# A change to a kernel

A Trainium2 kernel in raw Bass. Each change is traced through the code before it is run; then its result is given, and at the end why.

## The inputs

From the reference program:

~~~python
kernel_name = 'mk_recurrent_d1_jaxref_r8_2c53a2'
~~~

The reference program's inputs, by name, type and shape:

~~~text
L0_attn_x: float32 [1, 2048, 128]
L0_attn_Wv: float32 [128, 128]
L0_attn_Wk: float32 [128, 128]
L0_attn_Wq: float32 [128, 128]
L0_attn_Wo: float32 [128, 128]
L0_attn_bo: float32 [128]
L0_ffn_Wqkv: float32 [6, 128, 3072]
L0_ffn_q_scale: float32 [6, 64]
L0_ffn_k_scale: float32 [6, 64]
L0_ffn_Wo: float32 [6, 1024, 128]
L0_ffn_ln_g: float32 [6, 128]
L0_ffn_ln_b: float32 [6, 128]
L0_ffn_W1: float32 [6, 128, 682]
L0_ffn_b1: float32 [6, 682]
L0_ffn_W2: float32 [6, 341, 128]
L0_ffn_b2: float32 [6, 128]
~~~

## The kernel

This version passes the check below. Parts that the changes do not touch are left out, as marked.

~~~python
from contextlib import ExitStack
import numpy as np
import concourse.bass as bass
from concourse import mybir
F32 = mybir.dt.float32
F32R = mybir.dt.float32r
BF16 = mybir.dt.bfloat16
ALU = mybir.AluOpType
ACT = mybir.ActivationFunctionType
AX = mybir.AxisListType
P = 128
SEQ = 2048
DIM = 128
TILES = SEQ // P
BANK = 512
GH = 16
# ... lines 17 to 25 stand in the diff
HD = 64
PAIRS = NH // 2
WIN = 32
NWIN = P // WIN
KEYS = 2 * WIN
INNER = NH * HD
FF = int(DIM * 4 * 2 / 3)
FFT = 3
FFL = FF - (FFT - 1) * P
# ... lines 35 to 37 left out
def need(eng, sem, value):
    if not isinstance(value, int) or value > 0:
        eng.wait_ge(sem, value)
def layer_of(n):
    l = n // TILES if isinstance(n, int) else (n >> 4)
    return l if isinstance(n, int) else l.with_bounds(min_val=0, max_val=DEPTH - 1)
def build(nc, x, wv, wk, wq, wo, bo, lqkv, lqs, lks, lwo, lg, lb, lw1, lb1, lw2, lb2,
          rope, carry_scale, mask, eye, out):
    scratch = nc.dram_tensor("split_operands", [4, DIM, SEQ], F32, kind="Internal").ap()
    max_scratch = nc.dram_tensor("maxima", [2, TILES, P], F32, kind="Internal").ap()
    persistent = ExitStack()
    def keep(name, shape, dt=F32):
        return persistent.enter_context(nc.sbuf_tensor(name, shape, dt))
    with persistent:
        ident = keep("ident", [P, P])
        X = keep("X", [P, 1 + SEQ])
        att = keep("att", [P, SEQ])
        with ExitStack() as ctx:
            vtok = ctx.enter_context(nc.sbuf_tensor("vtok", [P, TILES, DIM], F32))
            otok = ctx.enter_context(nc.sbuf_tensor("otok", [P, TILES, DIM], F32))
# ... lines 58 to 64 left out
def stage_a(nc, x, wq, wk, wv, wo, bo, eye, scratch, ident, X, vtok, wout, bout):
    with ExitStack() as ctx:
        def sb(name, shape, dt=F32):
            return ctx.enter_context(nc.sbuf_tensor(name, shape, dt))
        def sem(name):
            return ctx.enter_context(nc.semaphore(name))
        xin = sb("xin", [P, TILES, DIM])
        xc = sb("xc", [P, TILES, DIM])
        sq = sb("sq", [P, TILES, DIM])
# ... lines 74 to 78 left out
        ps = ctx.enter_context(nc.psum_tensor("psA", [P, 8, BANK], F32))
# ... lines 80 to 101 left out
        def _(dve):
# ... lines 103 to 114 left out
            dve.reciprocal(rstd[:], std[:]).then_inc(v_rstd, 1)
            dve.wait_ge(v_rstd, 2)
            dve.tensor_tensor(xc[:], xc[:], rstd[:].unsqueeze(2).broadcast_to([P, TILES, DIM]),
                              ALU.mult).then_inc(v_xn, 1)
            for m in range(8):
# ... lines 120 to 122 left out
                dve.tensor_copy(hi, ps[:, m, :]).then_inc(v_hi, 1)
                dve.wait_ge(v_hi, m + 1)
                dve.tensor_tensor(lo, ps[:, m, :], hi.bitcast(F32), ALU.subtract).then_inc(v_lo, 1)
        @block.scalar
        def _(act):
            act.wait_ge(v_xc, 1)
            act.activation(sq[:], xc[:], ACT.Square).then_inc(a_sq, 1)
            act.wait_ge(v_rstd, 1)
            act.activation(std[:], rstd[:], ACT.Sqrt).then_inc(a_std, 1)
            for c in range(4):
                act.wait_ge(p_xt, c + 1)
                act.activation(X[:, 1 + c * BANK:1 + (c + 1) * BANK], ps[:, c, :], ACT.Copy).then_inc(a_xt, 1)
            for c in range(4):
                act.wait_ge(p_v, c + 1)
                act.activation(vtok[:, 4 * c:4 * c + 4, :], ps[:, c, :].rearrange("p (t d) -> p t d", t=4),
                               ACT.Copy).then_inc(a_v, 1)
        @block.tensor
        def _(pe):
            pe.wait_ge(cst_in, 48)
            pe.wait_ge(v_xn, 1)
            for t in range(TILES):
                last = pe.transpose(ps[:, t // 4, t % 4 * P:(t % 4 + 1) * P], xc[:, t, :], ident[:])
                if t % 4 == 3:
                    last.then_inc(p_xt, 1)
            pe.wait_ge(w_in, 48)
            pe.wait_ge(a_xt, 4)
            for m in range(8):
                n, c = m // 4, m % 4
                pe.matmul(ps[:, m, :], w[:, n, :], X[:, 1 + c * BANK:1 + (c + 1) * BANK],
                          start=True, stop=True).then_inc(p_qk, 1)
            for t in range(TILES):
                if t % 4 == 0:
                    pe.wait_ge(v_lo, t // 4 + 1)
                last = pe.matmul(ps[:, t // 4, t % 4 * P:(t % 4 + 1) * P], X[:, 1 + t * P:1 + (t + 1) * P],
# ... lines 157 to 164 stand in the diff
            return ctx.enter_context(nc.sbuf_tensor(name, shape, dt))
        def pb(name, shape):
            return ctx.enter_context(nc.psum_tensor(name, shape, F32))
        def sem(name):
            return ctx.enter_context(nc.semaphore(name))
        qs = sb("qs", [P, GBUF, SEQ], F32R)
        ks = sb("ks", [P, GBUF, SEQ], F32R)
        zero2 = sb("zero2", [2, SEQ], F32R)
        vs = sb("vs", [P, 2, TILES, VCOL])
        prob = sb("prob", [P, PSLOTS, SEQ])
        part = sb("part", [P, 2, TILES, 4])
        nmax = sb("nmax", [P, TILES])
        nmax_hi = sb("nmax_hi", [TILES, P], F32R)
# ... lines 178 to 194 stand in the diff
            for w in range(WARM):
                step(w, w, 0)
            with eng.Fori(0, 3) as g:
                for k in range(WARM, WARM + 4 * TILES):
                    step(g * (4 * TILES) + k, k, g)
            for w in range(WARM + 12 * TILES, TOTAL):
                step(w, w, 0)
        @block.sync
        def _(sp):
            def load(h, b):
                rows = bass.ds(h * GD, GD)
                for r, (qn, kn) in enumerate(((0, 2), (0, 3), (1, 2), (1, 3))):
# ... lines 207 to 214 stand in the diff
                sp.dma_start(qs[SPLIT:SPLIT + 2, b, :].bitcast(F32),
                             max_scratch.rearrange("r t q -> r (t q)")).then_inc(max_rows, 16)
            sp.wait_ge(g_init, 3)
# ... lines 218 to 234 stand in the diff
            pool.memset(zero2[:].bitcast(F32), 0.0).then_inc(g_init, 1)
            pool.memset(vs[:], 0.0).then_inc(g_init, 1)
            pool.wait_ge(g_init, 2)
            pool.memset(vs[:, :, :, GD:GD + 1], 1.0).then_inc(g_init, 1)
            pool.wait_ge(g_init, 3)
            def values(h, b):
                pool.tensor_copy(vs[:, b, :, 0:GD], vtok[:, :, bass.ds(h * GD, GD)]).then_inc(g_vs, 1)
            values(0, 0)
# ... lines 243 to 249 stand in the diff
            for b in range(GBUF):
                dve.memset(qs[:, b, :].bitcast(F32), 0.0)
# ... lines 252 to 309 stand in the diff
            walk(act, step)
            save_o(GH - 1, True)
# ... lines 312 to 338 stand in the diff
                if t == 0 and half == 0:
                    pe.wait_ge(max_rows, (w // TILES + 1) * 16)
                if k > 0:
                    pe.wait_ge(a_exp, w * 2 + half - 1)
                for cc in range(2):
                    last = pe.matmul(ps_exp[:, half, cc * BANK:(cc + 1) * BANK], ks[:, b, t * P:(t + 1) * P],
                                     qs[:, b, (2 * half + cc) * BANK:(2 * half + cc + 1) * BANK],
# ... lines 346 to 386 stand in the diff
            return ctx.enter_context(nc.semaphore(name))
        ot = ctx.enter_context(nc.sbuf_tensor("ot", [P, SEQ], F32))
        ps = ctx.enter_context(nc.psum_tensor("psC", [P, 8, BANK], F32))
        p_t, a_t, p_w, v_w = sem("p_t"), sem("a_t"), sem("p_w"), sem("v_w")
        block = ctx.enter_context(nc.Block())
        @block.tensor
        def _(pe):
            for t in range(TILES):
                last = pe.transpose(ps[:, t // 4, t % 4 * P:(t % 4 + 1) * P], otok[:, t, :], ident[:])
                if t % 4 == 3:
                    last.then_inc(p_t, 1)
            for c in range(4):
                pe.wait_ge(a_t, c + 1)
                pe.matmul(ps[:, 4 + c, :], wout[:], ot[:, c * BANK:(c + 1) * BANK],
                          start=True, stop=True).then_inc(p_w, 1)
        @block.scalar
        def _(act):
            for c in range(4):
                act.wait_ge(p_t, c + 1)
                act.activation(ot[:, c * BANK:(c + 1) * BANK], ps[:, c, :], ACT.Copy).then_inc(a_t, 1)
        @block.vector
        def _(dve):
            for c in range(4):
                dve.wait_ge(p_w, c + 1)
                dve.tensor_scalar(att[:, c * BANK:(c + 1) * BANK], ps[:, 4 + c, :], bout[:, 0:1], None,
                                  ALU.add).then_inc(v_w, 1)
            dve.wait_ge(v_w, 4)
def stage_d(nc, lqkv, lqs, lks, lwo, lg, lb, lw1, lb1, lw2, lb2, rope, carry_scale, mask, ident, X):
    with ExitStack() as ctx:
        def sb(name, shape, dt=F32):
            return ctx.enter_context(nc.sbuf_tensor(name, shape, dt))
        def sem(name):
            return ctx.enter_context(nc.semaphore(name))
        wqkv = sb("wqkv", [P, 2, 3 * INNER])
        wo_sb = sb("wo_sb", [P, PAIRS, DIM])
        w1_sb = sb("w1_sb", [P, 2, FFT * P])
# ... lines 423 to 442 left out
        sq = sb("sqD", [P, 2, INNER])
# ... lines 444 to 452 left out
        shifted = sb("shifted", [P, NH * KEYS])
        prob = sb("probD", [P, NH * KEYS])
        den = sb("den", [P, NH])
        rden = sb("rdenD", [P, NH])
        pT = sb("pT", [P, PAIRS, P])
        on = sb("on", [P, INNER])
# ... lines 459 to 464 left out
        yn = sb("yn", [P, P])
        gate = sb("gate", [P, FFT, P])
        hid = sb("hid", [P, FFT, P])
        big = [ctx.enter_context(nc.psum_tensor(f"big{n}", [P, 2 * BANK], F32)) for n in range(3)]
        small = [ctx.enter_context(nc.psum_tensor(f"small{n}", [P, BANK], F32)) for n in range(2)]
        par, cst = sem("par"), sem("cst")
        w_qkv, w_o, w_1, w_2, vmoved = sem("w_qkv"), sem("w_o"), sem("w_1"), sem("w_2"), sem("vmoved")
        g_memset, v_memset, v_cst = sem("g_memset"), sem("v_memset"), sem("v_cst")
        (p_tq, p_tk, p_ot, p_q, p_mu, p_k, p_wo, p_v, p_var, p_pt, p_gate, p_a, p_s, p_pv, p_w2) = (
            sem(f"p_{n}") for n in ("tq", "tk", "otD", "q", "mu", "k", "wo", "vD", "var", "pt", "gate", "a", "s",
                                    "pvD", "w2"))
        (a_carry, a_qT, a_kT, a_oT, a_sqq, a_sqk, a_v, a_norm, a_std, a_pT, a_gelu, a_exp) = (
            sem(f"a_{n}") for n in ("carry", "qT", "kT", "oT", "sqq", "sqk", "vD", "norm", "stdD", "pT", "gelu", "expD"))
# ... lines 478 to 481 left out
        (g_addq, g_mulq, g_addk, g_mulk, g_xs, g_tab, g_ys) = (
            sem(f"g_{n}") for n in ("addq", "mulq", "addk", "mulk", "xs", "tab", "ys"))
        block = ctx.enter_context(nc.Block())
        NPAR, NQKV, NO, N1, N2, NVM = 15 * DEPTH, 5, 2, 2, FFT, 10
# ... lines 486 to 492 left out
        def on_tile(i, lag):
            n = i - lag
            return None if isinstance(n, int) and not 0 <= n < STEPS else n
        def upto(value):
            return min(value, STEPS) if isinstance(value, int) else value
        @block.sync
        def _(sp):
            def load_qkv(l):
                whole = wqkv[:, bass.ds(l & 1, 1), :].rearrange("f o d -> f (o d)")
                for part in range(2):
                    src = lqkv[l, :, part * INNER:(part + 1) * INNER].rearrange("f (s p d) -> f s p d", s=2, d=HD)
# ... lines 504 to 507 left out
            def load_o(l):
                src = lwo[l].rearrange("(s p d) n -> s d p n", s=2, d=HD)
# ... lines 510 to 518 left out
            def move_v(n, r, first=False):
# ... lines 520 to 526 left out
                for s in range(2):
                    half = slice(s * PAIRS * HD, (s + 1) * PAIRS * HD)
# ... lines 529 to 570 left out
        def _(pool):
# ... lines 572 to 587 left out
            def prepare(n, before):
# ... lines 589 to 592 left out
                src = rope_sb[:, bass.ds(t, 1), :, :].rearrange("p o k d -> p (o k) d")
                fac = scales[:, bass.ds(l, 1), :, :].rearrange("p o k d -> p (o k) d")
                pool.tensor_tensor(tab[:], src, fac, ALU.mult).then_inc(g_tab, 1)
            def step(i):
# ... lines 597 to 602 left out
                if (n := on_tile(i, 0)) is not None:
                    pool.wait_ge(v_rk, n + 1)
                    for part, (add, turned, mul) in enumerate(((g_addq, p_tq, g_mulq), (g_addk, p_tk, g_mulk))):
                        pool.wait_ge(add, n + 1)
                        need(pool, turned, n)
                        pool.tensor_tensor(rotn[:, part].rearrange("p (h d) -> p h d", d=HD),
                                           rot[:, part].rearrange("p (h d) -> p h d", d=HD),
                                           rnorm[:, part].unsqueeze(2).broadcast_to([P, NH, HD]),
                                           ALU.mult).then_inc(mul, 1)
                if (n := on_tile(i, 3)) is not None:
                    pool.wait_ge(v_y, n + 1)
# ... lines 614 to 623 left out
        def _(dve):
            dve.memset(b1col[:], 0.0).then_inc(v_memset, 1)
            dve.memset(w1_sb[:], 0.0).then_inc(v_memset, 1)
# ... lines 627 to 632 left out
            dve.tensor_copy(ident_b[:], ident[:]).then_inc(v_cst, 1)
            dve.wait_ge(par, NPAR * 16)
            dve.wait_ge(g_memset, 3)
            def rotate(part, ps):
                x3 = ps[:].rearrange("p (h d) -> p h d", d=HD)
                r1 = rot[:, part].rearrange("p (h d) -> p h d", d=HD)
                r2 = rot2[:, part].rearrange("p (h d) -> p h d", d=HD)
                half = HD // 2
                dve.tensor_tensor(r1, x3, tab[:, 2 * part].unsqueeze(1).broadcast_to([P, NH, HD]), ALU.mult)
                for a, b in ((0, half), (half, 0)):
                    last = dve.tensor_tensor(r2[:, :, a:a + half], x3[:, :, b:b + half],
                                             tab[:, 2 * part + 1, a:a + half].unsqueeze(1)
                                             .broadcast_to([P, NH, half]), ALU.mult)
                return last
            def sum_squares(part, n, squares, s_sum):
                dve.wait_ge(squares, n + 1)
# ... lines 649 to 660 stand in the diff
                    dve.wait_ge(v_yc, n + 1)
                    need(dve, p_var, n)
                    dve.tensor_tensor(ysq[:], yc[:], yc[:], ALU.mult).then_inc(v_ysq, 1)
                if (n := on_tile(i, 0)) is not None:
                    dve.wait_ge(a_sqq, n + 1)
                    dve.wait_ge(g_tab, n + 1)
                    need(dve, g_mulq, n)
                    rotate(0, big[0]).then_inc(v_q, 1)
                if (n := on_tile(i, 5)) is not None:
                    l = layer_of(n)
                    dve.wait_ge(p_w2, n + 1)
                    cols = bass.ds((n & (TILES - 1)) * P + 1, P)
                    dve.scalar_tensor_tensor(out=X[:, cols], in0=small[0][:, 0:P], scalar=b2col[:, bass.ds(l, 1)],
                                             in1=Y[:, cols], op0=ALU.add, op1=ALU.add).then_inc(v_x, 1)
                if (n := on_tile(i, 0)) is not None:
                    dve.wait_ge(a_sqk, n + 1)
                    need(dve, g_mulk, n)
                    rotate(1, big[1]).then_inc(v_k, 1)
                    sum_squares(0, n, a_sqq, v_ssq)
                    sum_squares(1, n, a_sqk, v_ssk)
# ... lines 681 to 686 stand in the diff
                    dve.tensor_tensor(Y[:, cols], small[0][:, 0:P], X[:, cols], ALU.add).then_inc(v_y, 1)
                if (n := on_tile(i, 0)) is not None:
                    dve.wait_ge(a_norm, n + 1)
                    need(dve, g_mulk, n)
                    dve.reciprocal(rnorm[:], norm[:]).then_inc(v_rk, 1)
                if (n := on_tile(i, 4)) is not None:
                    l = layer_of(n)
                    dve.wait_ge(a_std, n + 1)
                    dve.reciprocal(rstd[:], std[:]).then_inc(v_rstd, 1)
                    dve.wait_ge(v_rstd, n + 1)
                    dve.scalar_tensor_tensor(out=yn0[:], in0=yc[:], scalar=-1.0, in1=rstd[:], op0=ALU.mult,
                                             op1=ALU.mult).then_inc(v_yn0, 1)
                    dve.wait_ge(v_yn0, n + 1)
                    need(dve, p_a, n)
                    dve.tensor_scalar(yn[:], yn0[:], gcol[:, bass.ds(l, 1)], bcol[:, bass.ds(l, 1)], ALU.mult,
                                      ALU.add).then_inc(v_yn, 1)
                if (n := on_tile(i, 1)) is not None:
                    s3 = big[1][:].rearrange("p (h k) -> p h k", k=KEYS)
                    dve.wait_ge(p_s, n + 1)
                    dve.tensor_reduce(mx[:], s3, AX.X, ALU.max).then_inc(v_max, 1)
                    dve.wait_ge(v_max, n + 1)
                    need(dve, a_exp, n)
# ... lines 709 to 714 stand in the diff
                    dve.wait_ge(a_gelu, n + 1)
                    need(dve, p_w2, n)
                    for j in range(FFT):
                        last = dve.scalar_tensor_tensor(
# ... lines 719 to 731 stand in the diff
        def _(act):
            for l in range(DEPTH):
                half = HD // 2
                for k, vec in ((0, lqs), (2, lks)):
                    row = vec[l].rearrange("(o d) -> o d", o=1)
                    act.dma_start(scales[:, l, k, :], row.broadcast_to([P, HD])).then_inc(par, 16)
                    for a, b in ((0, half), (half, 0)):
                        act.dma_start(scales[:, l, k + 1, a:a + half],
                                      row[:, b:b + half].broadcast_to([P, half])).then_inc(par, 16)
# ... lines 741 to 743 left out
            for l in range(DEPTH):
                for a in range(2):
                    for j in range(FFT):
                        rows = P if j < FFT - 1 else FFL
                        src = lb1[l, a * FF + j * P:a * FF + j * P + rows].rearrange("(d o) -> d o", o=1)
                        act.dma_start(b1col[0:rows, a, j, l:l + 1], src).then_inc(par, 16)
            act.wait_ge(par, NPAR * 16)
            act.wait_ge(cst, 48)
            def copy(dst, src):
                return act.activation(dst, src, ACT.Copy)
            def step(i):
                if (n := on_tile(i, 1)) is not None:
                    need(act, p_s, n)
# ... lines 757 to 771 stand in the diff
                    for s in range(2):
                        rows = slice(s * HD, (s + 1) * HD)
                        last = copy(kT[rows, :, s, WIN:WIN + P], big[2][rows].rearrange("p (q t) -> p q t", t=P))
                    last.then_inc(a_kT, 1)
                if (n := on_tile(i, 2)) is not None:
                    act.wait_ge(p_pt, n + 1)
                    need(act, p_pv, n)
                    copy(pT[:].rearrange("p q t -> p (q t)"), big[0][:]).then_inc(a_pT, 1)
                if (n := on_tile(i, 0)) is not None:
                    act.wait_ge(p_v, n + 1)
                    need(act, vmoved, (n - 2) * (NVM * 16))
                    copy(vtile[:, bass.ds(n & 3, 1), :].rearrange("p o d -> p (o d)"), big[2][:]).then_inc(a_v, 1)
                if (n := on_tile(i, 1)) is not None:
                    act.wait_ge(p_tq, n + 1)
                    copy(qT[:].rearrange("p q t -> p (q t)"), big[0][:]).then_inc(a_qT, 1)
                if (n := on_tile(i, 0)) is not None:
                    act.wait_ge(v_clamp, n + 1)
                    need(act, v_rk, n)
                    act.activation(norm[:], clamped[:], ACT.Sqrt).then_inc(a_norm, 1)
                if (n := on_tile(i, 4)) is not None:
# ... lines 792 to 797 stand in the diff
                    for j in range(FFT):
# ... lines 799 to 809 stand in the diff
            pe.wait_ge(v_memset, 5)
            pe.wait_ge(v_cst, 2)
            def turn(ps, src):
                for p in range(PAIRS):
                    last = pe.transpose(ps[:, p * P:(p + 1) * P], src[:, p * P:(p + 1) * P], ident[:])
                return last
            def project(ps, part, l):
                w = wqkv[:, bass.ds(l & 1, 1), :].rearrange("f o d -> f (o d)")
                for h in range(2):
                    at = part * INNER + h * BANK
                    last = pe.matmul(ps[:, h * BANK:(h + 1) * BANK], xs[:], w[:, at:at + BANK],
# ... lines 821 to 826 stand in the diff
                if (n := on_tile(i, 4)) is not None:
                    pe.wait_ge(g_ys, n + 1)
# ... lines 829 to 844 stand in the diff
                    turn(big[2], rotn[:, 1]).then_inc(p_tk, 1)
                if (n := on_tile(i, 5)) is not None:
                    pe.wait_ge(v_hid, n + 1)
                    pe.wait_ge(w_2, (layer_of(n) + 1) * (N2 * 16))
                    for j in range(FFT):
                        last = pe.matmul(small[0][:, 0:P], w2_sb[:, j, :], hid[:, j, :],
                                         start=(j == 0), stop=(j == FFT - 1))
                    last.then_inc(p_w2, 1)
                if (n := on_tile(i, 2)) is not None:
                    pe.wait_ge(a_exp, n + 1)
                    pe.wait_ge(v_q, upto(i + 1))
                    need(pe, a_qT, upto(i - 1))
                    turn(big[0], prob).then_inc(p_pt, 1)
                if (n := on_tile(i, 0)) is not None:
                    need(pe, a_kT, i)
                    project(big[2], 2, layer_of(n)).then_inc(p_v, 1)
                if (n := on_tile(i, 1)) is not None:
                    need(pe, v_q, upto(i + 1))
                    need(pe, a_pT, i - 1)
                    turn(big[0], rotn[:, 0]).then_inc(p_tq, 1)
                if (n := on_tile(i, 3)) is not None:
                    pe.wait_ge(a_oT, n + 1)
                    pe.wait_ge(w_o, (layer_of(n) + 1) * (NO * 16))
                    need(pe, v_x, n - 1)
                    for p in range(PAIRS):
                        last = pe.matmul(small[0][:, 0:P], wo_sb[:, p, :], oT[:, p, :],
                                         start=(p == 0), stop=(p == PAIRS - 1))
                    last.then_inc(p_wo, 1)
                if (n := on_tile(i, 1)) is not None:
                    pe.wait_ge(a_qT, n + 1)
                    pe.wait_ge(a_kT, n + 1)
                    pe.wait_ge(v_k, upto(i + 1))
                    need(pe, v_sub, i - 1)
                    first = ((n & (TILES - 1)) + TILES - 1) >> 4
                    if not isinstance(n, int):
                        first = first.with_bounds(min_val=0, max_val=1)
                    m = mask_b[:, bass.ds(first, 1), :].broadcast_to([P, PAIRS, KEYS])
                    for h in range(2):
                        pe.matmul(big[1][:, h * BANK:(h + 1) * BANK].rearrange("p (h k) -> p h k", k=KEYS),
                                  ident_b[:], m, start=True, stop=False, skip_group_check=True)
                    for p in range(PAIRS):
                        for c in range(NWIN):
                            rows = slice(c * WIN, (c + 1) * WIN)
                            last = pe.matmul(big[1][rows, p * P:(p + 1) * P], qT[:, p, rows],
# ... lines 889 to 903 stand in the diff
                    pe.wait_ge(a_v, upto(i + 1))
                    need(pe, a_kT, upto(i))
                    need(pe, a_oT, upto(i - 2))
                    for p in range(PAIRS):
                        for c in range(NWIN):
                            rows = slice(c * WIN, (c + 1) * WIN)
# ... lines 910 to 915 stand in the diff
        def sem(name):
            return ctx.enter_context(nc.semaphore(name))
        xin = ctx.enter_context(nc.sbuf_tensor("xinE", [P, TILES, DIM], F32))
        g = ctx.enter_context(nc.sbuf_tensor("gE", [P, SEQ], F32))
        z = ctx.enter_context(nc.sbuf_tensor("zE", [P, SEQ], F32))
        res = ctx.enter_context(nc.sbuf_tensor("resE", [P, TILES, DIM], F32))
        ps = ctx.enter_context(nc.psum_tensor("psE", [P, 4, BANK], F32))
        x_in, stored, a_g, v_z, p_z, v_res = (sem(n) for n in ("x_inE", "storedE", "a_g", "v_z", "p_z", "v_res"))
# ... lines 924 to 938 left out
        def _(dve):
            dve.wait_ge(x_in, 16)
            for c in range(4):
                cols = slice(c * BANK, (c + 1) * BANK)
                dve.wait_ge(a_g, c + 1)
                dve.tensor_tensor(z[:, cols], att[:, cols], g[:, cols], ALU.mult).then_inc(v_z, 1)
            for c in range(4):
                dve.wait_ge(p_z, c + 1)
                dve.tensor_tensor(res[:, 4 * c:4 * c + 4], ps[:, c, :].rearrange("p (t d) -> p t d", t=4),
                                  xin[:, 4 * c:4 * c + 4], ALU.add).then_inc(v_res, 1)
        @block.tensor
        def _(pe):
            for t in range(TILES):
                if t % 4 == 0:
                    pe.wait_ge(v_z, t // 4 + 1)
                last = pe.transpose(ps[:, t // 4, t % 4 * P:(t % 4 + 1) * P], z[:, t * P:(t + 1) * P], ident[:])
                if t % 4 == 3:
                    last.then_inc(p_z, 1)
def shape_tables():
    f = np.float32
    half = np.arange(0, HD, 2, dtype=f)
# ... lines 960 to 973 left out
    first = ok & ((np.arange(P)[:, None] >= WIN) | (key >= WIN))
# ... lines 975 to 993 left out
~~~

## The check

Each version is built for the chip and then run in the instruction-level simulator with its race detector on. The run must end, and the outputs must be finite and agree with the reference within bounds. A version can fail by a data race, a semaphore race, a deadlock, NaN or inf, wrong values, a read of memory that it has not written, or a refusal by the build. The simulator fills memory that was never written with NaN and refuses most reads of bytes that still belong to an earlier tile.

## Change 1, to the kernel above

~~~diff
--- before.py
+++ after.py
@@ -17,9 +17,12 @@
 GD = DIM // GH
 SPLIT = 4 * GD
 GBUF = 4
+MAXSTEP = 13
+RING = 3
+ROUND = 4 * (4 * TILES + 2)
 LEAD = 20
 PSLOTS = 8
-PVB = 2
+PVLAG = 2
 VCOL = 32
 DEPTH = 6
 NH = 16
@@ -157,8 +160,24 @@
                                  w[:, 2, :], start=True, stop=True)
                 if t % 4 == 3:
                     last.then_inc(p_v, 1)
+def ring_slots():
+    slots, n = {}, 0
+    for w in range(-LEAD, GH * TILES):
+        if w + LEAD < GH * TILES:
+            for c in range(4):
+                slots["scores", w + LEAD, c] = n
+                n += 1
+        h = w // TILES
+        if h >= 1 and w % TILES == PVLAG:
+            slots["output", h - 1] = n
+            n += 1
+        if h < GH - 1 and w % TILES == MAXSTEP:
+            slots["maxima", h + 1] = n
+            n += 1
+    slots["output", GH - 1] = n
+    return slots
 def stage_b(nc, scratch, max_scratch, ident, vtok, otok):
-    WARM = 8
+    WARM = 20
     TOTAL = GH * TILES
     with ExitStack() as ctx:
         def sb(name, shape, dt=F32):
@@ -178,17 +197,17 @@
         nmax_lo = sb("nmax_lo", [TILES, P], F32R)
         oacc = sb("oacc", [P, BANK])
         rden = sb("rden", [P, 4, 4])
-        ps_max = pb("ps_max", [P, 2, BANK])
+        ps_ring = pb("ps_ring", [P, RING, BANK])
         ps_exp = pb("ps_exp", [P, 2, 2 * BANK])
         ps_o = pb("ps_o", [P, BANK])
-        ps_misc = pb("ps_misc", [P, BANK])
         loaded = [sem(f"loaded{b}") for b in range(GBUF)]
         max_out, max_rows = sem("max_out"), sem("max_rows")
         g_init, v_init, g_vs = sem("g_init"), sem("v_init"), sem("g_vs")
-        p_max, v_red, v_nmax, p_maxt, v_mhi, v_mlo = (
-            sem(n) for n in ("p_max", "v_red", "v_nmax", "p_maxt", "v_mhi", "v_mlo"))
-        p_exp, a_exp, p_pv, a_oacc, p_ot, v_rden, v_otok = (
-            sem(n) for n in ("p_exp", "a_exp", "p_pv", "a_oacc", "p_otr", "v_rdenB", "v_otok"))
+        p_max, v_ring, v_nmax, p_maxt, v_mhi = (
+            sem(n) for n in ("p_max", "v_ring", "v_nmax", "p_maxt", "v_mhi"))
+        p_exp, a_exp, p_pv, a_oacc, p_ot, v_rden = (
+            sem(n) for n in ("p_exp", "a_exp", "p_pv", "a_oacc", "p_otr", "v_rdenB"))
+        slots = ring_slots()
         LOADS = 9
         block = ctx.enter_context(nc.Block())
         def walk(eng, step):
@@ -207,8 +226,8 @@
                     sp.dma_start(qs[r * GD:(r + 1) * GD, b, :].bitcast(F32), scratch[qn, rows, :]).then_inc(loaded[b], 16)
                     sp.dma_start(ks[r * GD:(r + 1) * GD, b, :].bitcast(F32), scratch[kn, rows, :]).then_inc(loaded[b], 16)
                 sp.dma_start(qs[SPLIT:SPLIT + 2, b, :].bitcast(F32), zero2[:].bitcast(F32)).then_inc(loaded[b], 16)
-            def put_max(h, b):
-                sp.wait_ge(v_mlo, h + 1)
+            def put_max(h, b, used):
+                sp.wait_ge(v_ring, used)
                 for r, src in ((0, nmax_hi), (1, nmax_lo)):
                     sp.dma_start(max_scratch[r], src[:].bitcast(F32)).then_inc(max_out, 16)
                 sp.wait_ge(max_out, h * 32 + 32)
@@ -218,17 +237,17 @@
             sp.wait_ge(v_init, 4)
             for h in range(GBUF):
                 load(h, h)
-            put_max(0, 0)
-            def head(h, k):
-                put_max(h, k % GBUF)
+            put_max(0, 0, slots["maxima", 0] + 1)
+            def head(h, k, lead):
+                put_max(h, k % GBUF, lead * ROUND + (slots["maxima", k] + 1))
                 sp.wait_ge(p_exp, 2 * TILES * h)
-                sp.wait_ge(p_pv, (TILES // PVB) * (h - 1) + 1) if k > 1 else None
+                sp.wait_ge(p_pv, TILES * (h - 1) + 1) if k > 1 else None
                 load(h + GBUF - 1, (k - 1) % GBUF)
             with sp.Fori(0, 3) as g:
                 for k in range(1, 5):
-                    head(g * 4 + k, k)
+                    head(g * 4 + k, k, g)
             for h in range(13, GH):
-                put_max(h, h % GBUF)
+                put_max(h, h % GBUF, slots["maxima", h] + 1)
             sp.wait_ge(max_rows, 16 * GH)
         @block.gpsimd
         def _(pool):
@@ -243,7 +262,7 @@
             values(1, 1)
             with pool.Fori(1, GH // 2) as hh:
                 for b in range(2):
-                    pool.wait_ge(p_pv, (TILES // PVB) * (hh * 2 + b - 1))
+                    pool.wait_ge(p_pv, TILES * (hh * 2 + b - 1))
                     values(hh * 2 + b, b)
         @block.vector
         def _(dve):
@@ -252,58 +271,61 @@
                 dve.memset(ks[:, b, :].bitcast(F32), 0.0).then_inc(v_init, 1)
             dve.wait_ge(v_init, 4)
             dve.memset(ks[SPLIT:SPLIT + 2, :, :].bitcast(F32), 1.0).then_inc(v_init, 1)
-            def reduce_tile(u, ku):
+            def reduce_tile(u, ku, lead):
                 t, b = ku % TILES, ku // TILES % 2
                 for c in range(4):
                     dve.wait_ge(p_max, u * 4 + c + 1)
-                    dve.tensor_reduce(part[:, b, t, c:c + 1], ps_max[:, c % 2, :], AX.X, ALU.max).then_inc(v_red, 1)
+                    dve.tensor_reduce(part[:, b, t, c:c + 1], ps_ring[:, slots["scores", ku, c] % RING, :], AX.X,
+                                      ALU.max).then_inc(v_ring, 1)
                 if t == TILES - 1:
-                    dve.wait_ge(v_red, u * 4 + 4)
+                    dve.wait_ge(v_ring, lead * ROUND + (slots["scores", ku, 3] + 1))
                     if ku >= TILES:
                         dve.wait_ge(p_maxt, (u - (TILES - 1)) // TILES)
                     dve.tensor_reduce(nmax[:], part[:, b], AX.X, ALU.max, negate=True).then_inc(v_nmax, 1)
-            def split_max(h, first):
+            def split_max(h, kh):
+                src = ps_ring[0:TILES, slots["maxima", kh] % RING, 0:P]
                 dve.wait_ge(p_maxt, h + 1)
-                if not first:
+                if kh > 0:
                     dve.wait_ge(max_rows, h * 16)
-                dve.tensor_copy(nmax_hi[:], ps_misc[0:TILES, 0:P]).then_inc(v_mhi, 1)
+                dve.tensor_copy(nmax_hi[:], src).then_inc(v_mhi, 1)
                 dve.wait_ge(v_mhi, h + 1)
-                dve.tensor_tensor(nmax_lo[:], ps_misc[0:TILES, 0:P], nmax_hi[:].bitcast(F32),
-                                  ALU.subtract).then_inc(v_mlo, 1)
-            def finish_head(h):
+                dve.tensor_tensor(nmax_lo[:], src, nmax_hi[:].bitcast(F32), ALU.subtract).then_inc(v_ring, 1)
+            def finish_head(h, kh):
                 dve.wait_ge(p_ot, h + 1)
-                o = ps_misc[:].rearrange("p (s c m) -> p c s m", s=4, c=4)
+                if kh == GH - 1:
+                    dve.wait_ge(v_ring, slots["output", kh])
+                o = ps_ring[:, slots["output", kh] % RING, :].rearrange("p (s c m) -> p c s m", s=4, c=4)
                 dve.reciprocal(rden[:], o[:, :, :, GD]).then_inc(v_rden, 1)
                 dve.wait_ge(v_rden, h + 1)
                 dve.tensor_tensor(otok[:, :, bass.ds(h * GD, GD)].rearrange("p (c s) d -> p c s d", c=4),
                                   o[:, :, :, 0:GD], rden[:].unsqueeze(3).broadcast_to([P, 4, 4, GD]),
-                                  ALU.mult).then_inc(v_otok, 1)
+                                  ALU.mult).then_inc(v_ring, 1)
             for u in range(LEAD):
-                reduce_tile(u, u)
-                if u == TILES + 1:
-                    split_max(0, True)
+                reduce_tile(u, u, 0)
+                if u - LEAD == MAXSTEP - TILES:
+                    split_max(0, 0)
             def step(w, k, lead):
                 if not (isinstance(w, int) and w + LEAD >= TOTAL):
-                    reduce_tile(w + LEAD, k + LEAD)
-                if k % TILES == 1 and k > 1:
-                    finish_head(lead * 4 + (k // TILES - 1))
-                if k % TILES == 13 and k < TOTAL - TILES:
-                    split_max(lead * 4 + (k // TILES + 1), False)
+                    reduce_tile(w + LEAD, k + LEAD, lead)
+                if k % TILES == PVLAG and k > PVLAG:
+                    finish_head(lead * 4 + (k // TILES - 1), k // TILES - 1)
+                if k % TILES == MAXSTEP and k < TOTAL - TILES:
+                    split_max(lead * 4 + (k // TILES + 1), k // TILES + 1)
             walk(dve, step)
-            finish_head(GH - 1)
+            finish_head(GH - 1, GH - 1)
         @block.scalar
         def _(act):
             def step(w, k, lead):
                 for half in range(2):
                     act.wait_ge(p_exp, w * 2 + half + 1)
                     if k >= PSLOTS:
-                        act.wait_ge(p_pv, lead * (4 * TILES // PVB) + (k // PVB - PSLOTS // PVB + 1))
+                        act.wait_ge(p_pv, lead * (4 * TILES) + (k - PSLOTS + 1))
                     act.activation(prob[:, k % PSLOTS, half * 2 * BANK:(half + 1) * 2 * BANK],
                                    ps_exp[:, half, :], ACT.Exp, scale=GD ** -0.5).then_inc(a_exp, 1)
-                if k % TILES == 0 and k > 0:
-                    save_o(lead * 4 + (k // TILES - 1), k > TILES)
+                if k % TILES == 1 and k > 1:
+                    save_o(lead * 4 + (k // TILES - 1), k > TILES + 1)
             def save_o(h, later):
-                act.wait_ge(p_pv, (h + 1) * (TILES // PVB))
+                act.wait_ge(p_pv, (h + 1) * TILES)
                 if later:
                     act.wait_ge(p_ot, h)
                 act.activation(oacc[:], ps_o[:], ACT.Copy).then_inc(a_oacc, 1)
@@ -312,27 +334,26 @@
         @block.tensor
         def _(pe):
             pe.wait_ge(v_init, 5)
-            def max_scores(u, ku, c):
-                b, t, n = ku // TILES % GBUF, ku % TILES, u * 4 + c
+            def free_slot(n, lead):
+                if n >= RING:
+                    pe.wait_ge(v_ring, lead * ROUND + (n - RING + 1))
+                return n % RING
+            def max_scores(u, ku, c, lead):
+                b, t = ku // TILES % GBUF, ku % TILES
                 if t == 0 and c == 0:
                     pe.wait_ge(loaded[b], ((u - ku % (GBUF * TILES)) // (GBUF * TILES) + 1) * (LOADS * 16))
-                if ku > 0 or c >= 2:
-                    pe.wait_ge(v_red, n - 1)
-                pe.matmul(ps_max[:, c % 2, :], qs[:, b, t * P:(t + 1) * P], ks[:, b, c * BANK:(c + 1) * BANK],
+                r = free_slot(slots["scores", ku, c], lead)
+                pe.matmul(ps_ring[:, r, :], qs[:, b, t * P:(t + 1) * P], ks[:, b, c * BANK:(c + 1) * BANK],
                           start=True, stop=True).then_inc(p_max, 1)
-            def turn_max(h, first):
+            def turn_max(h, kh, lead):
                 pe.wait_ge(v_nmax, h + 1)
-                if not first:
-                    pe.wait_ge(v_otok, h - 1) if not isinstance(h, int) or h > 1 else None
-                pe.transpose(ps_misc[0:TILES, 0:P], nmax[:], ident[:]).then_inc(p_maxt, 1)
-            def turn_o(h):
+                r = free_slot(slots["maxima", kh], lead)
+                pe.transpose(ps_ring[0:TILES, r, 0:P], nmax[:], ident[:]).then_inc(p_maxt, 1)
+            def turn_o(h, kh, lead):
                 pe.wait_ge(a_oacc, h + 1)
-                if isinstance(h, int) and h + 2 > GH:
-                    pe.wait_ge(v_otok, h)
-                else:
-                    pe.wait_ge(v_mlo, h + 2)
+                r = free_slot(slots["output", kh], lead)
                 for s in range(4):
-                    last = pe.transpose(ps_misc[:, s * P:(s + 1) * P], oacc[:, s * P:(s + 1) * P], ident[:])
+                    last = pe.transpose(ps_ring[:, r, s * P:(s + 1) * P], oacc[:, s * P:(s + 1) * P], ident[:])
                 last.then_inc(p_ot, 1)
             def exp_scores(w, k, half):
                 b, t = k // TILES % GBUF, k % TILES
@@ -346,41 +367,43 @@
                                      start=True, stop=True)
                 last.then_inc(p_exp, 1)
             def value_products(w, k):
-                kk = k - PVB
-                h = kk // TILES
-                if kk % TILES == 0:
-                    pe.wait_ge(g_vs, (w - PVB) // TILES + 1)
+                kk = k - PVLAG
+                h, t = kk // TILES, kk % TILES
+                if t == 0:
+                    pe.wait_ge(g_vs, (w - PVLAG) // TILES + 1)
                     if kk >= TILES:
-                        pe.wait_ge(a_oacc, (w - PVB) // TILES)
-                pe.wait_ge(a_exp, w * 2)
-                for m in range(PVB):
-                    t = (kk + m) % TILES
-                    for c in range(4):
-                        last = pe.matmul(ps_o[32 * c:32 * c + VCOL, :], vs[:, h % 2, t, :],
-                                         prob[:, (kk + m) % PSLOTS, c * BANK:(c + 1) * BANK],
-                                         start=(t == 0), stop=(t == TILES - 1), skip_group_check=True)
+                        pe.wait_ge(a_oacc, (w - PVLAG) // TILES)
+                pe.wait_ge(a_exp, (w - PVLAG) * 2 + 2)
+                for c in range(4):
+                    last = pe.matmul(ps_o[32 * c:32 * c + VCOL, :], vs[:, h % 2, t, :],
+                                     prob[:, kk % PSLOTS, c * BANK:(c + 1) * BANK],
+                                     start=(t == 0), stop=(t == TILES - 1), skip_group_check=True)
                 last.then_inc(p_pv, 1)
             for u in range(LEAD):
                 for c in range(4):
-                    max_scores(u, u, c)
-                if u == TILES + 1:
-                    turn_max(0, True)
+                    max_scores(u, u, c, 0)
+                if u - LEAD == MAXSTEP - TILES:
+                    turn_max(0, 0, 0)
             def step(w, k, lead):
                 ahead = not (isinstance(w, int) and w + LEAD >= TOTAL)
-                for half in range(2):
-                    exp_scores(w, k, half)
-                    if ahead:
-                        max_scores(w + LEAD, k + LEAD, 2 * half)
-                        max_scores(w + LEAD, k + LEAD, 2 * half + 1)
-                if k % PVB == 0 and k > 0:
+                if ahead:
+                    max_scores(w + LEAD, k + LEAD, 0, lead)
+                    max_scores(w + LEAD, k + LEAD, 1, lead)
+                exp_scores(w, k, 0)
+                exp_scores(w, k, 1)
+                if ahead:
+                    max_scores(w + LEAD, k + LEAD, 2, lead)
+                    max_scores(w + LEAD, k + LEAD, 3, lead)
+                if k >= PVLAG:
                     value_products(w, k)
-                if k % TILES == 1 and k > 1:
-                    turn_o(lead * 4 + (k // TILES - 1))
-                if k % TILES == 13 and k < TOTAL - TILES:
-                    turn_max(lead * 4 + (k // TILES + 1), False)
+                if k % TILES == PVLAG and k > PVLAG:
+                    turn_o(lead * 4 + (k // TILES - 1), k // TILES - 1, lead)
+                if k % TILES == MAXSTEP and k < TOTAL - TILES:
+                    turn_max(lead * 4 + (k // TILES + 1), k // TILES + 1, lead)
             walk(pe, step)
-            value_products(TOTAL, TOTAL)
-            turn_o(GH - 1)
+            for w in range(TOTAL, TOTAL + PVLAG):
+                value_products(w, w)
+            turn_o(GH - 1, GH - 1, 0)
 def stage_c(nc, ident, otok, wout, bout, att):
     with ExitStack() as ctx:
         def sem(name):
@@ -649,12 +672,6 @@
                 dve.tensor_reduce(ssum[:, part], sq[:, part].rearrange("p (h d) -> p h d", d=HD), AX.X,
                                   ALU.add).then_inc(s_sum, 1)
             def step(i):
-                if (n := on_tile(i, 2)) is not None:
-                    dve.wait_ge(a_exp, n + 1)
-                    dve.tensor_reduce(den[:], prob[:].rearrange("p (h k) -> p h k", k=KEYS), AX.X,
-                                      ALU.add).then_inc(v_den, 1)
-                    dve.wait_ge(v_den, n + 1)
-                    dve.reciprocal(rden[:], den[:]).then_inc(v_rden, 1)
                 if (n := on_tile(i, 4)) is not None:
                     dve.wait_ge(p_mu, n + 1)
                     dve.tensor_tensor(yc[:], small[1][:, 0:P], ys[:], ALU.subtract).then_inc(v_yc, 1)
@@ -681,6 +698,12 @@
                     dve.wait_ge(v_ssk, n + 1)
                     need(dve, a_norm, n)
                     dve.tensor_scalar(clamped[:], ssum[:], 1e-24, None, ALU.max).then_inc(v_clamp, 1)
+                if (n := on_tile(i, 2)) is not None:
+                    dve.wait_ge(a_exp, n + 1)
+                    dve.tensor_reduce(den[:], prob[:].rearrange("p (h k) -> p h k", k=KEYS), AX.X,
+                                      ALU.add).then_inc(v_den, 1)
+                    dve.wait_ge(v_den, n + 1)
+                    dve.reciprocal(rden[:], den[:]).then_inc(v_rden, 1)
                 if (n := on_tile(i, 3)) is not None:
                     dve.wait_ge(p_wo, n + 1)
                     cols = bass.ds((n & (TILES - 1)) * P + 1, P)
@@ -709,6 +732,13 @@
                     dve.tensor_tensor(shifted[:].rearrange("p (h k) -> p h k", k=KEYS), s3,
                                       mx[:].unsqueeze(2).broadcast_to([P, NH, KEYS]), ALU.subtract)\
                        .then_inc(v_sub, 1)
+                if (n := on_tile(i, 2)) is not None:
+                    dve.wait_ge(p_pv, n + 1)
+                    dve.wait_ge(v_rden, n + 1)
+                    need(dve, p_ot, n)
+                    dve.tensor_tensor(on[:].rearrange("p (h d) -> p h d", d=HD),
+                                      big[2][:].rearrange("p (h d) -> p h d", d=HD),
+                                      rden[:].unsqueeze(2).broadcast_to([P, NH, HD]), ALU.mult).then_inc(v_on, 1)
                 if (n := on_tile(i, 4)) is not None:
                     l = layer_of(n)
                     dve.wait_ge(p_a, n + 1)
@@ -719,13 +749,6 @@
                             out=hid[:, j, :], in0=small[0][:, j * P:(j + 1) * P],
                             scalar=b1col[:, 0, j, bass.ds(l, 1)], in1=gate[:, j, :], op0=ALU.add, op1=ALU.mult)
                     last.then_inc(v_hid, 1)
-                if (n := on_tile(i, 2)) is not None:
-                    dve.wait_ge(p_pv, n + 1)
-                    dve.wait_ge(v_rden, n + 1)
-                    need(dve, p_ot, n)
-                    dve.tensor_tensor(on[:].rearrange("p (h d) -> p h d", d=HD),
-                                      big[2][:].rearrange("p (h d) -> p h d", d=HD),
-                                      rden[:].unsqueeze(2).broadcast_to([P, NH, HD]), ALU.mult).then_inc(v_on, 1)
             pipeline(dve, step)
             dve.wait_ge(v_x, STEPS)
         @block.scalar
@@ -757,15 +780,18 @@
                     need(act, a_kT, n)
                     act.activation(kT[:, :, :, 0:WIN], kT[:, :, :, P:P + WIN], ACT.Copy,
                                    scale=cscale[:, 0:1]).then_inc(a_carry, 1)
+                if (n := on_tile(i, 0)) is not None:
+                    act.wait_ge(p_q, n + 1)
+                    need(act, v_ssq, n)
+                    act.activation(sq[:, 0], big[0][:], ACT.Square).then_inc(a_sqq, 1)
                 if (n := on_tile(i, 3)) is not None:
                     act.wait_ge(p_ot, n + 1)
                     need(act, p_wo, n)
                     copy(oT[:].rearrange("p q t -> p (q t)"), big[2][:]).then_inc(a_oT, 1)
                 if (n := on_tile(i, 0)) is not None:
-                    for part, ready, summed, done in ((0, p_q, v_ssq, a_sqq), (1, p_k, v_ssk, a_sqk)):
-                        act.wait_ge(ready, n + 1)
-                        need(act, summed, n)
-                        act.activation(sq[:, part], big[part][:], ACT.Square).then_inc(done, 1)
+                    act.wait_ge(p_k, n + 1)
+                    need(act, v_ssk, n)
+                    act.activation(sq[:, 1], big[1][:], ACT.Square).then_inc(a_sqk, 1)
                 if (n := on_tile(i, 1)) is not None:
                     act.wait_ge(p_tk, n + 1)
                     act.wait_ge(a_carry, n + 1)
@@ -792,6 +818,11 @@
                     act.wait_ge(p_var, n + 1)
                     need(act, v_rstd, n)
                     act.activation(std[:], small[1][:, 0:P], ACT.Sqrt, bias=eps[:, 0:1]).then_inc(a_std, 1)
+                if (n := on_tile(i, 1)) is not None:
+                    act.wait_ge(v_sub, n + 1)
+                    need(act, p_pt, n)
+                    need(act, v_den, n)
+                    act.activation(prob[:], shifted[:], ACT.Exp).then_inc(a_exp, 1)
                 if (n := on_tile(i, 4)) is not None:
                     act.wait_ge(p_gate, n + 1)
                     need(act, v_hid, n)
@@ -799,11 +830,6 @@
                         last = act.activation(gate[:, j, :], small[1][:, j * P:(j + 1) * P], ACT.Gelu,
                                               bias=b1col[:, 1, j, bass.ds(layer_of(n), 1)])
                     last.then_inc(a_gelu, 1)
-                if (n := on_tile(i, 1)) is not None:
-                    act.wait_ge(v_sub, n + 1)
-                    need(act, p_pt, n)
-                    need(act, v_den, n)
-                    act.activation(prob[:], shifted[:], ACT.Exp).then_inc(a_exp, 1)
             pipeline(act, step)
         @block.tensor
         def _(pe):
@@ -821,6 +847,11 @@
                                      start=True, stop=True)
                 return last
             def step(i):
+                if (n := on_tile(i, 0)) is not None:
+                    pe.wait_ge(g_xs, n + 1)
+                    pe.wait_ge(w_qkv, (layer_of(n) + 1) * (NQKV * 16))
+                    need(pe, a_qT, n - 1)
+                    project(big[0], 0, layer_of(n)).then_inc(p_q, 1)
                 if (n := on_tile(i, 3)) is not None:
                     pe.wait_ge(v_on, n + 1)
                     turn(big[2], on).then_inc(p_ot, 1)
@@ -829,16 +860,11 @@
                     need(pe, a_gelu, n)
                     pe.matmul(small[1][:, 0:P], mean_w[:], ys[:], start=True, stop=True).then_inc(p_mu, 1)
                 if (n := on_tile(i, 0)) is not None:
-                    pe.wait_ge(g_xs, n + 1)
-                    pe.wait_ge(w_qkv, (layer_of(n) + 1) * (NQKV * 16))
-                    need(pe, a_qT, n - 1)
-                    project(big[0], 0, layer_of(n)).then_inc(p_q, 1)
+                    need(pe, v_sub, n - 1)
+                    project(big[1], 1, layer_of(n)).then_inc(p_k, 1)
                 if (n := on_tile(i, 4)) is not None:
                     pe.wait_ge(v_ysq, n + 1)
                     pe.matmul(small[1][:, 0:P], mean_w[:], ysq[:], start=True, stop=True).then_inc(p_var, 1)
-                if (n := on_tile(i, 0)) is not None:
-                    need(pe, v_sub, n - 1)
-                    project(big[1], 1, layer_of(n)).then_inc(p_k, 1)
                 if (n := on_tile(i, 1)) is not None:
                     pe.wait_ge(g_mulk, n + 1)
                     need(pe, a_oT, i - 2)
@@ -889,15 +915,6 @@
                                              kT[:, p, :, c * WIN:c * WIN + KEYS], start=False, stop=True,
                                              skip_group_check=True)
                     last.then_inc(p_s, 1)
-                if (n := on_tile(i, 4)) is not None:
-                    pe.wait_ge(v_yn, n + 1)
-                    pe.wait_ge(w_1, (layer_of(n) + 1) * (N1 * 16))
-                    need(pe, v_y, upto(i - 2))
-                    for ps, a, done in ((small[1], 1, p_gate), (small[0], 0, p_a)):
-                        for j in range(FFT):
-                            last = pe.matmul(ps[:, j * P:(j + 1) * P], w1_sb[:, a, j * P:(j + 1) * P], yn[:],
-                                             start=True, stop=True)
-                        last.then_inc(done, 1)
                 if (n := on_tile(i, 2)) is not None:
                     pe.wait_ge(a_pT, n + 1)
                     pe.wait_ge(vmoved, (n + 1) * (NVM * 16))
@@ -910,6 +927,15 @@
                             last = pe.matmul(big[2][rows, p * P:(p + 1) * P], pT[:, p, rows], vwin[:, c, :, p, :],
                                              start=True, stop=True, skip_group_check=True)
                     last.then_inc(p_pv, 1)
+                if (n := on_tile(i, 4)) is not None:
+                    pe.wait_ge(v_yn, n + 1)
+                    pe.wait_ge(w_1, (layer_of(n) + 1) * (N1 * 16))
+                    need(pe, v_y, upto(i - 2))
+                    for ps, a, done in ((small[1], 1, p_gate), (small[0], 0, p_a)):
+                        for j in range(FFT):
+                            last = pe.matmul(ps[:, j * P:(j + 1) * P], w1_sb[:, a, j * P:(j + 1) * P], yn[:],
+                                             start=True, stop=True)
+                        last.then_inc(done, 1)
             pipeline(pe, step)
 def stage_e(nc, x, ident, X, att, out):
     with ExitStack() as ctx:
~~~

### Trace

1. The hunks, in order.
- Constants: `MAXSTEP = 13`, `RING = 3`, `ROUND = 4 * (4 * TILES + 2)`; `PVB` becomes `PVLAG = 2`.
- `ring_slots()` is new; `WARM` goes from 8 to 20.
- PSUM: `ps_max` (2 banks) and `ps_misc` (1) become `ps_ring` (3). Semaphores `v_red`, `v_mlo`, `v_otok` merge into `v_ring`.
- SP: `put_max` waits on `v_ring`; `p_pv` now counts single tiles. Pool: the same `p_pv` scaling.
- DVE stage B: `reduce_tile`, `split_max`, `finish_head` index the ring and increment `v_ring`.
- ACT stage B: `p_pv` thresholds, `save_o` one step later.
- PE stage B: `free_slot`, new order of score products, value products per tile.
- Stage D, DVE: the `den` block and the `on` block move. ACT: the two squares split, exp goes before Gelu. PE: the q projection goes first, k goes before variance, and the gate products go after the value products.

2. PSUM space in stage B: `ps_ring` 3 banks, `ps_exp` 2 * 2 = 4, `ps_o` 1, total 8. The Trainium skill's PSUM page gives 8 banks of 2 KiB per partition, so this fits.

3. Loop periodicity. One trip of `Fori` covers 64 steps: 256 score slots, 4 outputs, 4 maxima, 264 in all. `ROUND` = 4 * 66 = 264, and 264 / 3 = 88, so the physical bank is the same in each trip. The loop covers k = 20..83, and the tail starts at w = 212. The highest key used inside is `ku` = 103. Outputs fall at k = 34, 50, 66, 82, keys 1 to 4, and all exist. The period closes.

4. Slot numbers in the lead-in. `for w in range(-LEAD, GH * TILES)` starts at w = -20.
- w = -20: scores of tile 0 take n = 0..3. `w // TILES` = -2, `w % TILES` = 12. Nothing else.
- w = -19: scores of tile 1 take n = 4..7. `h` = -2 and `w % TILES` = -19 + 32 = 13. Test: `if h < GH - 1 and w % TILES == MAXSTEP`. -2 < 15 holds and 13 == 13 holds. So `slots["maxima", -1] = 8`, and n becomes 9.
- w = -18: scores of tile 2 take n = 9..12.
- w = -3: `h` = -1, `w % TILES` = 13, so `slots["maxima", 0]` is assigned after tile 17.

The output test carries `h >= 1`; the maxima test has no lower bound.

5. Question: does any engine produce or consume slot 8? On DVE, the lead-in calls `split_max(0, 0)` under `if u - LEAD == MAXSTEP - TILES`, that is u - 20 == -3, u = 17 only. On PE, `turn_max(0, 0, 0)` has the same test. At u = 1 (w = -19) neither fires. Slot 8 therefore has no transpose and no `then_inc(v_ring, 1)`. Every slot number above 8 is one larger than the number of real consumptions before it.

6. Does the extra number open a race in the ring first? `free_slot` waits for `n - RING + 1`.
- n = 9, bank 0: waits `v_ring` >= 7. The previous holder is n = 6, the seventh real consumption. Covered.
- n = 10, bank 1: waits 8; previous holder n = 7, the eighth. Covered.
- n = 11, bank 2: waits 9; the ninth real consumption is n = 9, while the previous holder is n = 5. Covered, one stricter than needed.

For larger n the wait asks for slots through n - 2 instead of n - 3. The ring acts as two deep, and this alone does not block. No bank is overwritten early.

7. The same numbering on DVE's own wait. In `reduce_tile` at `t == TILES - 1`: `dve.wait_ge(v_ring, lead * ROUND + (slots["scores", ku, 3] + 1))`. The first such tile is u = ku = 15, lead 0. Real scores before it number 15 * 4 = 60, plus the spare slot, so tile 15 takes n = 61..64. The threshold is 65.

Increments available: each of tiles 0..15 executes four `tensor_reduce(...).then_inc(v_ring, 1)`, giving 16 * 4 = 64. No `split_max` has run (u = 17 is later in the DVE queue), and `finish_head` is later still.

8. Can another engine supply the 65th? The printed increments of `v_ring` are in `reduce_tile`, `split_max` and `finish_head`, all on DVE. SP waits on it in `put_max` and PE waits on it in `free_slot`. The next DVE increment is in tile 16, behind the blocked wait. Nothing can satisfy 65.

9. The state of the others at that point. PE reaches tile 15 with n = 61 waiting 59 up to n = 64 waiting 62, all satisfied, so DVE does get its 64 reductions. PE then issues tile 16: n = 65 waits 63 and passes, n = 66 waits 64 and passes, n = 67 waits 65 and stops. SP stays in `put_max(0, 0, slots["maxima", 0] + 1)`. ACT waits for `p_exp` >= 1, and PE has not left the lead-in loop, so it never comes. All of stage B stands still.

10. Does anything fail before that? Stage A's products are unchanged. In the stage B lead-in, `loaded[b]` waits precede the score products, reductions wait on `p_max` at `u * 4 + c + 1`, and a bank is rewritten only after its reduction (step 6). Ring banks are held by PE and DVE in turn, each pass ordered by a semaphore. The Python keys used all exist at trace time, so the build raises no missing key. `v_ring` only rises from one engine, so no wait is met by competing increments.

11. The remaining stage B changes, briefly. Prob slot k % 8 is reused after `p_pv` >= k - 7, which is the product of tile k - 8. `a_exp` >= `(w - PVLAG) * 2 + 2` covers both halves of that tile. `save_o` at k % 16 == 1 waits for `(h + 1) * TILES` products; PE issues the sixteenth at k = 17 for head 0, after both `exp_scores`, so ACT's own exps of step 17 do not wait for the save. These close.

12. Stage D, briefly. The q projection waits `need(pe, a_qT, n - 1)`, covering the last copy out of `big[0]`. ACT's exp of tile i - 1 needs `v_den` >= i - 1, and DVE now issues that reduction before the maxima of the same step. `on` waits for `p_pv`, which PE issues before the gate products. No cycle shows in the printed lines, and execution does not reach this stage.

13. Weighing. The one fault is certain on every schedule: `ring_slots` counts a maxima slot at w = -19 that no engine uses, so the first maximum over `part` waits for `v_ring` >= 65 with 64 increments possible ahead of it on the same queue. DVE stops in the lead-in of stage B, then PE, SP and ACT stop behind it. The forecast is a hang, with no race or wrong value before it.

Verdict before the run: it deadlocks (chance of passing: 2 in 100).

### Result

The version deadlocked.

~~~text
DeadlockException: Deadlock detected!
simulate(): machine quiescent with 41 timeline(s) still parked — deadlock:
  core 0 I-10164: parked on SemWait { wait: SyncWait { sync_type: semaphore, id: 136, ant_name: Some("p_pv"), wait_mode: sem_ge_reg, wait_value: None, wait_reg: Some("Pool_tmp_483") }, receive_overhead_ns: 8 }
  core 0 I-2484: parked on SemWait { wait: SyncWait { sync_type: semaphore, id: 134, ant_name: Some("p_exp"), wait_mode: sem_ge_imm, wait_value: Some(1), wait_reg: None }, receive_overhead_ns: 8 }
  core 0 I-249: parked on SemWait { wait: SyncWait { sync_type: semaphore, id: 130, ant_name: Some("v_ring"), wait_mode: sem_ge_imm, wait_value: Some(74), wait_reg: None }, receive_overhead_ns: 0 }
[cut]
~~~

## Trying a fix

Steps 4 to 8 found this fault. SP's line, `v_ring` 74, is `slots["maxima", 0] + 1`: 72 scores plus the spare slot of w = -19. ACT's `p_exp` 1 and Pool's `p_pv` are step 9's standstill. The list is cut.

~~~diff
--- before.py
+++ after.py
@@ -172,5 +172,5 @@
             slots["output", h - 1] = n
             n += 1
-        if h < GH - 1 and w % TILES == MAXSTEP:
+        if -1 <= h < GH - 1 and w % TILES == MAXSTEP:
             slots["maxima", h + 1] = n
             n += 1
~~~

With h = -2 excluded, maximum 0 keeps its place at w = -3 and becomes slot 72. Tile 15 then waits for 64, which its own reductions supply, and SP waits for 73. Later slots drop by one together, so `ROUND` = 264 and bank agreement stay. PE and DVE visit scores, output and maximum in the numbered order. The risk is a hidden fault in the reordered stage D, whose lines are partly left out; its printed waits close. Chance of passing: 84 in 100.

The patched version passed the check.

The run confirms that the lower bound cures the deadlock, and that nothing hidden behind it fails the check in the reordered stage D; the patched version was not run on a chip. The patch adds no order beyond the change's own and gives up nothing of it: with key -1 gone, each wait in `free_slot` asks for the release of the bank's previous holder and for nothing later. No run tested the other hunks alone.

## Why change 1 failed

The rule that decides the case is that a wait for a count needs that many increments that are neither queued behind it nor held back by it in another way. It follows from the code, since DVE alone raises `v_ring` and runs its queue in order. Before the change the waits on `v_red`, `v_mlo` and `v_otok` took their thresholds from the tile or head number, each on its own semaphore, as in `dve.wait_ge(v_red, u * 4 + 4)`, so no table could count a slot that nobody used. A chip would hang too: the debugging page of the Trainium skill lists unsatisfiable semaphore waits as a cause of hangs.

The trace in hindsight. The verdict before the run was right. Step 4 found the uncalled slot 8, and step 7 decided the case; both hold. One detail of step 6 is false and decides nothing: at n = 11 the last real holder of bank 2, n = 5, is the sixth real consumption, so the wait for 9 is three stricter than needed, not one. Step 9 placed SP in its first `put_max`, which the message confirms, and its claim about ACT fits the message. The failing run never reached the later changes that steps 11 and 12 closed. The patched version, which differs only in the lower bound, passed with them in place, and that settles them for the simulator. No deciding step rested on left-out lines.

To carry over. When several semaphores are merged into one count with thresholds from a precomputed slot table, check that every counted slot has an executed increment, walking the table's first trips with negative indices under Python's floor division and modulo.
